# A change to a kernel

A Trainium2 kernel in Tile for eight cores. Each change is traced through the code before it is run; then its result is given, and at the end why.

## The inputs

From the reference program:

~~~python
kernel_name = 'mk_macaron_d1_jaxref_r4_3ccc56'
~~~

The reference program's inputs, by name, type and shape, before any split over the cores:

~~~text
L0_attn_x: bfloat16 [8, 512, 256]
L0_attn_wq_w: bfloat16 [256, 256]
L0_attn_wk_w: bfloat16 [256, 256]
L0_attn_wv_w: bfloat16 [256, 256]
L0_attn_q_norm_w: bfloat16 [256]
L0_attn_k_norm_w: bfloat16 [256]
L0_attn_alpha_w: bfloat16 [1, 16384]
L0_attn_theta_w: bfloat16 [1, 16384]
L0_attn_eta_w: bfloat16 [1, 16384]
L0_attn_mem_w0: bfloat16 [512, 256]
L0_attn_mem_w1: bfloat16 [256, 512]
L0_attn_mem_ln_w: bfloat16 [256]
L0_ffn_router_w: bfloat16 [256, 8]
L0_ffn_router_b: bfloat16 [8]
L0_ffn_sw1: bfloat16 [256, 512]
L0_ffn_sb1: bfloat16 [512]
L0_ffn_sw2: bfloat16 [512, 256]
L0_ffn_sb2: bfloat16 [256]
L0_ffn_rw1: bfloat16 [8, 256, 512]
L0_ffn_rb1: bfloat16 [8, 512]
L0_ffn_rw2: bfloat16 [8, 512, 256]
L0_ffn_rb2: bfloat16 [8, 256]
~~~

## The kernel

This version passes the check below. Parts that the changes do not touch are left out, as marked.

~~~python
from concourse import mybir
from concourse.masks import make_identity
BF = mybir.dt.bfloat16
F32 = mybir.dt.float32
I32 = mybir.dt.int32
ALU = mybir.AluOpType
ACT = mybir.ActivationFunctionType
AX = mybir.AxisListType.X
G8 = [list(range(8))]
AXES = ("core_a", "core_b", "hbm")
NCH = 8
MAGIC = 1585592812.0 + 30000.0
# ... lines 13 to 19 left out
def kernel(tc, ins, outs):
    nc = tc.nc
    out = outs[0]
    I = lambda n: ins["L0_" + n][:]
    V, S, P, T = nc.vector, nc.scalar, nc.gpsimd, nc.tensor
    with tc.sbuf_pool(name="const", bufs=1) as cp, tc.sbuf_pool(name="wk", bufs=1) as wk, \
            tc.sbuf_pool(name="wk2", bufs=2) as wk2, tc.sbuf_pool(name="sm", bufs=2) as sm, \
            tc.psum_pool(name="ps", bufs=1) as pp:
        UPT = ["hps", "ysum"]
        def ct(shape, dt, name):
# ... lines 30 to 69 stand in the diff
        V.memset(onesD[:], 1.0 / 256)
        onesf = ct([128, 128], F32, "onesf")
        V.memset(onesf[:], 1.0)
        ones1 = ct([1, 128], BF, "ones1")
        V.memset(ones1[:], 1.0)
# ... lines 75 to 78 left out
        mhalf = ct([128, 1], F32, "mhalf")
        V.memset(mhalf[:], -0.5)
        phalf = ct([128, 1], F32, "phalf")
        V.memset(phalf[:], 0.5)
        def rsq(dst, src, scale, eps, n):
# ... lines 84 to 167 stand in the diff
            mx = sm.tile([128, 8], F32, name="mx")
# ... lines 169 to 175 stand in the diff
            den = sm.tile([128, 8], F32, name="den")
            V.tensor_scalar(out=den[:], in0=th[:], scalar1=-1.0, scalar2=1.0, op0=ALU.mult, op1=ALU.add)
            V.reciprocal(den[:], den[:])
            ex = sm.tile([128, 8], F32, name="ex")
# ... lines 180 to 218 stand in the diff
        nrm_all = [ct([128, 8, 2], F32, f"nrm{t}") for t in range(NCH)]
        dln_all = [ct([128, 8, 2], F32, f"dln{t}") for t in range(NCH)]
        kk_all = [ct([128, 2048], BF, f"kka{t}") for t in range(NCH)]
        kT_all = [t_[:, 0:1024].rearrange("p (k R n) -> p k R n", k=2, R=8) for t_ in kk_all]
        ktm_all = [t_[:, 1024:2048].rearrange("p (b d) -> p b d", b=4) for t_ in kk_all]
# ... lines 224 to 229 left out
        fX = [kk_all[j][:].rearrange("p (R d) -> p R d", R=8) for j in range(4)]
        shared = [t_[:] for t_ in nrm_all + dln_all + kk_all + yr + dyT_all + dytm_all + sc_all + [fW0, fW1]]
        X1 = ct([128, 4, 256], F32, "X1")
        ktm = ct([128, 4, 256], BF, "ktm")
# ... lines 234 to 237 left out
        xn2Ts = ct([128, 4, 2, 128], BF, "xn2Ts")
        beta = ct([128, 8], F32, "beta")
        eta = ct([128, 8], F32, "eta")
        cth = ct([128, 8], F32, "cth")
        with tc.collective(replica_groups=G8, shared_outs=shared, sems=70) as cc:
            semi = [0]
            def bc(dst, src, acq, **kw):
                s_ = cc.sems[semi[0]]
                semi[0] += 1
                n = cc.remote_dma_broadcast_einops(dst, src, remote_sem=s_, **kw)
                cc.wait_inc(s_, n, acquire=[acq])
            def rms_a(nm, j, dn):
                ps = dn([128, 256], F32, "pj")
                for k in range(2):
                    T.matmul(ps[:], lhsT=xn2Ts[:, j, k, :], rhs=wT[nm][:, k, :], start=(k == 0), stop=(k == 1))
                th = wk.tile([128, 256], F32, name="pth")
                S.activation(th[:], ps[:], ACT.Tanh, scale=0.5)
                return ps, th
            def rms_b(ps, th):
                u = sm.tile([128, 256], F32, name="pu_")
                V.scalar_tensor_tensor(out=u[:], in0=th[:], scalar=1.0, in1=ps[:], op0=ALU.add, op1=ALU.mult)
                return u
            def rms_c(u):
                ms = sm.tile([128, 1], F32, name="ms")
                jk = wk.tile([128, 256], BF, name="junk")
                S.activation(jk[:], u[:], ACT.Square, accum_out=ms[:])
                return ms
            def rms_d(ms):
                r = sm.tile([128, 1], F32, name="pr")
                rsq(r[:], ms[:], 1.0 / 256, 4e-6, 1)
                return r
# ... lines 269 to 387 stand in the diff
            eh = 1e-6
            import struct
            bits = struct.unpack("<I", struct.pack("<f", eh))[0]
            hi_ = struct.unpack("<f", struct.pack("<I", bits & 0xFFFF0000))[0]
            V.memset(epsr[:], eh - hi_)
            V.memset(epsr[0:1], hi_)
            E = None
            Sx = lnS = None
            clip = None
            HAs = hps = None
            def b2_(a):
# ... lines 399 to 407 stand in the diff
                ct_ = cth[:, t:t + 1]
                last = t == NCH - 1
                kTt = kT_all[t]
                if t == 0:
                    hps = pp.tile([128, 512], F32, name="hps", tag="hps")
                    for h in range(2):
                        for k in range(2):
                            T.matmul(hps[64 * h:64 * h + 64, 0:256], lhsT=Wb[:, 64 * k:64 * k + 64], rhs=kTt[:, k, 4 * h:4 * h + 4, :].rearrange("p b n -> p (b n)"), start=(k == 0), stop=(k == 1))
                    Hc = hps[:, 0:256]
                else:
                    Hs = wk2.tile([128, 256], F32, name="Hs")
                    V.scalar_tensor_tensor(out=Hs[:], in0=hps[:, 256:512], scalar=clip[:], in1=HAs[:], op0=ALU.mult, op1=ALU.add)
                    Hc = Hs[:]
                    Wn = wk2.tile([128, 512], BF, name="Wb")
                    V.scalar_tensor_tensor(out=Wn[:, 256:512], in0=gp[:, 256:512], scalar=clip[:], in1=A[:, 256:512], op0=ALU.mult, op1=ALU.add)
                tT = wk2.tile([128, 256], F32, name="tT")
                S.activation(tT[:], Hc, ACT.Tanh, scale=0.5)
                uT = wk2.tile([128, 256], BF, name="uT")
                V.scalar_tensor_tensor(out=uT[:], in0=tT[:], scalar=1.0, in1=Hc, op0=ALU.add, op1=ALU.mult)
                W1T = Wb if t == 0 else Wn
                ysend = wk2.tile([128, 8, 2, 64], BF, name="ysend")
# ... lines 429 to 445 left out
                if t > 0:
# ... lines 447 to 454 left out
                    lnS, Wb, lnM = lnSn, Wn, lnN
# ... lines 456 to 471 left out
                V.tensor_tensor(out=L2[:], in0=cln[:], in1=lnM[:], op=ALU.mult)
                ncln = sm.tile([128, 2], F32, name="ncln")
                V.tensor_scalar(out=ncln[:], in0=cln[:], scalar1=-1.0, scalar2=None, op0=ALU.mult)
                LA = wk.tile([128, 2, 64], F32, name="LA")
                L2b = wk.tile([128, 2, 128], BF, name="L2b")
                cVK = wk.tile([128, 2, 64], F32, name="cVK")
                for k in range(2):
                    V.tensor_scalar(out=LA[:, k, :], in0=VK[:, t, k, :], scalar1=cln[:, k:k + 1], scalar2=None, op0=ALU.mult)
                    S.activation(L2b[:, k, :], onesD[:], ACT.Copy, scale=L2[:, k:k + 1])
                if t > 0:
                    S.activation(cG[:, 256:512], gp[:, 256:512], ACT.Copy, scale=clip[:])
                    Mn = wk2.tile([128, 512], F32, name="M")
                    P.tensor_tensor(out=Mn[:], in0=A[:], in1=cG[:], op=ALU.add)
                    if E is None:
                        Sn = cG
                    else:
                        Sn = wk2.tile([128, 512], F32, name="Sn")
                        P.tensor_tensor(out=Sn[:], in0=E[:], in1=cG[:], op=ALU.add)
                    Sx, M = Sn, Mn
                sg = wk2.tile([128, 256], F32, name="sg")
                V.tensor_scalar(out=sg[:], in0=t2[:], scalar1=0.5, scalar2=0.5, op0=ALU.mult, op1=ALU.add)
                htm = wk2.tile([128, 4, 2, 64], BF, name="htm")
# ... lines 494 to 500 stand in the diff
                yv = ysum[:, 0:128].rearrange("p (k n) -> p k n", k=2)
                y2 = wk.tile([128, 2, 64], BF, name="y2")
                S.activation(y2[:], yv, ACT.Square)
                lay = wk.tile([128, 2, 64], BF, name="lay")
                V.tensor_tensor(out=lay[:], in0=LA[:], in1=yv, op=ALU.mult)
                T.matmul(S1, lhsT=onesD[:], rhs=y2[:, 0, :], start=False, stop=False)
                T.matmul(S1, lhsT=onesD[:], rhs=y2[:, 1, :], start=False, stop=True)
                for k in range(2):
                    T.matmul(S2, lhsT=L2b[:, k, :], rhs=y2[:, k, :], start=(k == 0), stop=(k == 1))
                for k in range(2):
                    T.matmul(S3, lhsT=onesD[:], rhs=lay[:, k, :], start=(k == 0), stop=(k == 1))
                L2y = wk.tile([128, 2, 64], F32, name="L2y")
# ... lines 513 to 519 stand in the diff
                V.scalar_tensor_tensor(out=q2[:], in0=q1[:], scalar=-1.0 / (RC * RC), in1=S1, op0=ALU.mult, op1=ALU.mult)
                V.scalar_tensor_tensor(out=q3[:], in0=q2[:], scalar=RP, in1=q2[:], op0=ALU.add, op1=ALU.mult)
                V.scalar_tensor_tensor(out=r[:], in0=q3[:], scalar=RQ, in1=z0[:], op0=ALU.add, op1=ALU.mult)
                p_, r2, q_, r3, t_ = map(st64, ("p_", "r2", "q_", "r3", "t_"))
                u1 = wk.tile([128, 2, 64], F32, name="u1")
                u2 = wk.tile([128, 2, 64], F32, name="u2")
                V.tensor_tensor(out=p_[:], in0=r[:], in1=S2, op=ALU.mult)
                V.tensor_tensor(out=r2[:], in0=r[:], in1=r[:], op=ALU.mult)
                P.tensor_tensor(out=u2[:], in0=LA[:], in1=b2_(r[:]), op=ALU.mult)
                V.tensor_tensor(out=q_[:], in0=p_[:], in1=S3, op=ALU.subtract)
                V.tensor_tensor(out=r3[:], in0=r2[:], in1=r[:], op=ALU.mult)
                V.tensor_tensor(out=u1[:], in0=L2y[:], in1=b2_(r2[:]), op=ALU.mult)
                V.tensor_tensor(out=t_[:], in0=q_[:], in1=r3[:], op=ALU.mult)
                V.tensor_tensor(out=u1[:], in0=u2[:], in1=u1[:], op=ALU.subtract)
                v_ = wk.tile([128, 2, 64], F32, name="v_")
                V.tensor_tensor(out=v_[:], in0=b2_(t_[:]), in1=yv, op=ALU.mult)
                dyT = wk.tile([128, 2, 64], BF, name="dyT")
                V.tensor_tensor(out=dyT[:], in0=v_[:], in1=u1[:], op=ALU.add)
                dva, dma = dyT_all[t % 2], dytm_all[t % 2]
                bc(dva[:], dyT[:], dva[:], repeat="R p k f -> S p k R f")
                tpd = pp.tile([128, 512], BF, name="tpd", tag="misc")
                for k in range(2):
                    T.transpose(tpd[0:64, 128 * k:128 * k + 128], dyT[:, k, :], ident[:])
                dytm = wk.tile([64, 256], BF, name="dytm")
                S.copy(dytm[:], tpd[0:64, 0:256])
                bc(dma[:], dytm[:], dma[:], repeat="R (a b) f -> S (R a) b f", sizes=dict(b=4))
                a_ = wk2.tile([128, 4, 64], F32, name="a_")
                V.scalar_tensor_tensor(out=a_[:], in0=sgv, scalar=1.0, in1=htm[:, :, 0, :], op0=ALU.subtract, op1=ALU.mult)
                ds = wk2.tile([128, 4, 64], F32, name="ds")
                P.tensor_tensor(out=ds[:], in0=sgv, in1=a_[:], op=ALU.subtract)
                P.tensor_copy(htm[:, :, 1, :], htm[:, :, 0, :])
                A = wk2.tile([128, 512], F32, name="A")
                lnA = sm.tile([128, 2], F32, name="lnA")
                if t == 0:
                    E = lnE = None
                    S.activation(A[:], M[:], ACT.Copy, scale=be_)
                    V.tensor_scalar(out=lnA[:], in0=lnM[:], scalar1=be_, scalar2=None, op0=ALU.mult)
                else:
                    E = wk.tile([128, 512], F32, name="E")
                    lnE = sm.tile([128, 2], F32, name="lnE")
                    S.activation(E[:], Sx[:], ACT.Copy, scale=et_)
# ... lines 561 to 570 stand in the diff
                        for h in range(2):
                            for k in range(2):
                                T.matmul(hps[64 * h:64 * h + 64, c:c + 256], lhsT=src[:, 64 * k:64 * k + 64], rhs=kTn[:, k, 4 * h:4 * h + 4, :].rearrange("p b n -> p (b n)"), start=(k == 0), stop=(k == 1))
                    Ab = wk2.tile([128, 128], BF, name="Ab")
                    V.tensor_copy(Ab[:], A[:, 0:128])
                    hmm(Ab, 0)
                    HAs = wk2.tile([128, 256], F32, name="HAs")
                    S.copy(HAs[:], hps[:, 0:256])
                yh = wk.tile([128, 2, 64], F32, name="yh")
                V.tensor_tensor(out=yh[:], in0=b2_(r[:]), in1=yv, op=ALU.mult)
                dsend = sm.tile([128, 2], F32, name="dsend")
                e1 = wk.tile([128, 2, 64], F32, name="e1")
                for k in range(2):
                    V.scalar_tensor_tensor(out=e1[:, k, :], in0=yh[:, k, :], scalar=ncln[:, k:k + 1], in1=cVK[:, k, :], op0=ALU.mult, op1=ALU.add)
                for k in range(2):
                    e2 = wk.tile([128, 64], F32, name="e2")
                    V.scalar_tensor_tensor(out=e2[:], in0=e1[:, k, :], scalar=1.0, in1=yh[:, k, :], op0=ALU.mult, op1=ALU.mult, accum_out=dsend[:, k:k + 1])
                dhp = pp.tile([128, 2, 256], F32, name="dhp", tag="yp0")
                dh = dhp[:, 0, :].rearrange("p (b n) -> p b n", n=64)
                dv = dva[:].rearrange("p k R (a b) -> p k b (R a)", b=4)
                for b in range(4):
                    for k in range(2):
                        T.matmul(dh[:, b, :], lhsT=dv[:, k, b], rhs=Wb[:, 128 + 64 * k:192 + 64 * k], start=(k == 0), stop=(k == 1))
# ... lines 594 to 598 left out
                jk = wk2.tile([128, 256], BF, name="gjunk")
                for k in range(2):
                    for b in range(4):
                        T.matmul(gp[:, 128 + 64 * k:192 + 64 * k], lhsT=dma[:, b, 128 * k:128 * k + 128], rhs=htm[:, b, 0, :], start=(b == 0), stop=(b == 3))
                S.activation(jk[:, 128:256], gp[:, 128:256], ACT.Square, accum_out=nsend[:, 0:1])
                for k in range(2):
                    for b in range(4):
                        T.matmul(gp[:, 64 * k:64 * k + 64], lhsT=ktm_all[t][:, b, 128 * k:128 * k + 128], rhs=dH[:, b, :], start=(b == 0), stop=(b == 3))
                S.activation(jk[:, 0:128], gp[:, 0:128], ACT.Square, accum_out=nsend[:, 1:2])
                bc(nrm_all[t][:], nsend[:], nrm_all[t][:], repeat="R p f -> S p R f")
                if not last:
                    Gb = wk2.tile([128, 128], BF, name="Gb")
                    V.tensor_copy(Gb[:], gp[:, 0:128])
                red = sm.tile([128, 2], F32, name="red")
                V.reduce_sum(out=red[:], in_=dln_all[t][:].rearrange("p R c -> p c R"), axis=AX)
                dq = sm.tile([128, 1], F32, name="dq")
                dqj = sm.tile([128, 2], F32, name="dqj")
                V.scalar_tensor_tensor(out=dqj[:], in0=red[:], scalar=1.0, in1=red[:], op0=ALU.mult, op1=ALU.mult, accum_out=dq[:])
                if not last:
                    hmm(Gb, 256)
                tps = pp.tile([128, 32], F32, name="tps", tag="misc")
                T.matmul(tps[:, 16:17], lhsT=onesf[:], rhs=dq[:], start=True, stop=True)
# ... lines 621 to 635 stand in the diff
            V.scalar_tensor_tensor(out=lnN[:], in0=red[:], scalar=clip[:], in1=lnA[:], op0=ALU.mult, op1=ALU.add)
            Wb, lnM = Wn, lnN
            bc(fW0[:], Wb[:, 0:128].rearrange("p (k n) -> p k n", k=2), fW0[:], repeat="R p k f -> S p k R f")
            bc(fW1[:], Wb[0:64, 256:512], fW1[:], repeat="R (a b) f -> S (R a) b f", sizes=dict(b=4))
            lnd = wk.tile([128, 2, 128], F32, name="lnd")
            lnp = pp.tile([128, 512], F32, name="lnp", tag="misc")
            for k in range(2):
                V.tensor_scalar(out=lnd[:, k, :], in0=ident[:], scalar1=lnM[:, k:k + 1], scalar2=None, op0=ALU.mult)
                T.matmul(lnp[:, 128 * k:128 * k + 128], lhsT=onesf[:], rhs=lnd[:, k, :], start=True, stop=True)
# ... lines 645 to 674 stand in the diff
~~~

## The check

Each version is built for the chip and then run in the instruction-level simulator with its race detector on. The run must end, and the outputs must be finite and agree with the reference within bounds. A version can fail by a data race, a semaphore race, a deadlock, NaN or inf, wrong values, a read of memory that it has not written, or a refusal by the build. The simulator fills memory that was never written with NaN and refuses most reads of bytes that still belong to an earlier tile. Tile gives a tile its slot at its first write; tiles of one tag take their slots in the order in which the code first writes them, while other ready work may be reordered; a deadlock over slots is found when the kernel is built.

## Change 1, to the kernel above

~~~diff
--- before.py
+++ after.py
@@ -30,40 +30,48 @@
             return cp.tile(shape, dt, name=name)
         X0 = ct([128, 4, 256], BF, "X0")
         nc.sync.dma_start(out=X0[:], in_=I("attn_x")[0].rearrange("(j p) d -> p j d", p=128))
+        warm = ct([128, 1], F32, "warm")
+        V.memset(warm[:], 0.0)
+        S.activation(warm[:], warm[:], ACT.Gelu)
         rw = ct([128, 2, 8], BF, "rw")
         nc.sync.dma_start(out=rw[:], in_=I("ffn_router_w").rearrange("(k p) e -> p k e", p=128))
         rbr = ct([1, 8], BF, "rbr")
         nc.sync.dma_start(out=rbr[:], in_=I("ffn_router_b").unsqueeze(0))
         b1raw = ct([36, 128], BF, "b1raw")
+        b2 = ct([9, 256], BF, "b2")
         nc.sync.dma_start(out=b1raw[0:32], in_=I("ffn_rb1").rearrange("e (m p) -> (e m) p", p=128))
-        nc.sync.dma_start(out=b1raw[32:36], in_=I("ffn_sb1").rearrange("(m p) -> m p", p=128))
-        b2 = ct([9, 256], BF, "b2")
-        nc.sync.dma_start(out=b2[0:8], in_=I("ffn_rb2"))
-        nc.sync.dma_start(out=b2[8:9], in_=I("ffn_sb2").unsqueeze(0))
+        nc.scalar.dma_start(out=b1raw[32:36], in_=I("ffn_sb1").rearrange("(m p) -> m p", p=128))
+        nc.scalar.dma_start(out=b2[0:8], in_=I("ffn_rb2"))
+        nc.scalar.dma_start(out=b2[8:9], in_=I("ffn_sb2").unsqueeze(0))
         w1 = [ct([128, 2, 512], BF, f"w1_{e}") for e in range(9)]
         w2 = [ct([128, 4, 256], BF, f"w2_{e}") for e in range(9)]
+        wraw = {nm: ct([128, 2, 256], BF, f"w{nm}raw") for nm in ("q", "k", "v")}
+        m0raw = ct([64, 256], BF, "m0raw")
+        m1raw = ct([128, 2, 64], BF, "m1raw")
+        aw = ct([128, 3, 256], BF, "aw")
+        nraw = ct([1, 2, 256], BF, "nraw")
+        lnraw = ct([2, 128], BF, "lnraw")
+        def load_w(nm):
+            nc.sync.dma_start(out=wraw[nm][:], in_=I(f"attn_w{nm}_w").rearrange("(k p) h -> p k h", p=128))
         for e in range(9):
             s1 = I("ffn_rw1")[e] if e < 8 else I("ffn_sw1")
             s2 = I("ffn_rw2")[e] if e < 8 else I("ffn_sw2")
             nc.sync.dma_start(out=w1[e][:], in_=s1.rearrange("(k p) h -> p k h", p=128))
             nc.sync.dma_start(out=w2[e][:], in_=s2.rearrange("(k p) h -> p k h", p=128))
-        wraw = {}
-        for nm in ("q", "k", "v"):
-            wraw[nm] = ct([128, 2, 256], BF, f"w{nm}raw")
-            nc.sync.dma_start(out=wraw[nm][:], in_=I(f"attn_w{nm}_w").rearrange("(k p) h -> p k h", p=128))
-        m0raw = ct([64, 256], BF, "m0raw")
-        nc.sync.dma_start(out=m0raw[:], in_=I("attn_mem_w0"))
-        m1raw = ct([128, 2, 64], BF, "m1raw")
-        nc.sync.dma_start(out=m1raw[:], in_=I("attn_mem_w1").rearrange("(k p) h -> p k h", p=128))
-        aw = ct([128, 3, 256], BF, "aw")
-        for i, nm in enumerate(("alpha", "eta", "theta")):
-            for h in range(2):
-                nc.sync.dma_start(out=aw[64 * h:64 * h + 64, i, :], in_=I(f"attn_{nm}_w")[0].rearrange("(n d) -> n d", d=256))
-        nraw = ct([1, 2, 256], BF, "nraw")
-        nc.sync.dma_start(out=nraw[:, 0, :], in_=I("attn_q_norm_w").unsqueeze(0))
-        nc.sync.dma_start(out=nraw[:, 1, :], in_=I("attn_k_norm_w").unsqueeze(0))
-        lnraw = ct([2, 128], BF, "lnraw")
-        nc.sync.dma_start(out=lnraw[:], in_=I("attn_mem_ln_w").rearrange("(k p) -> k p", p=128))
+            if e == 1:
+                for i, nm in enumerate(("alpha", "eta", "theta")):
+                    for h in range(2):
+                        nc.scalar.dma_start(out=aw[64 * h:64 * h + 64, i, :], in_=I(f"attn_{nm}_w")[0].rearrange("(n d) -> n d", d=256))
+                nc.scalar.dma_start(out=nraw[:, 0, :], in_=I("attn_q_norm_w").unsqueeze(0))
+                nc.scalar.dma_start(out=nraw[:, 1, :], in_=I("attn_k_norm_w").unsqueeze(0))
+                nc.scalar.dma_start(out=lnraw[:], in_=I("attn_mem_ln_w").rearrange("(k p) -> k p", p=128))
+            if e == 4:
+                load_w("k")
+                load_w("v")
+            if e == 6:
+                nc.sync.dma_start(out=m0raw[:], in_=I("attn_mem_w0"))
+                nc.sync.dma_start(out=m1raw[:], in_=I("attn_mem_w1").rearrange("(k p) h -> p k h", p=128))
+        load_w("q")
         ident = ct([128, 128], BF, "ident")
         make_identity(nc, ident[:])
         onesD = ct([128, 128], BF, "onesD")
@@ -84,84 +92,82 @@
             tmp = sm.tile([128, n], F32, name=f"rsq{n}")
             V.tensor_scalar(out=tmp[:], in0=src, scalar1=scale, scalar2=eps, op0=ALU.mult, op1=ALU.add)
             P.tensor_tensor(out=dst, in0=tmp[:], in1=mhalf[:].broadcast_to((128, n)), op=ALU.pow)
-        def tp(dst, src, k, m, eng):
-            t_ = pp.tile([128, 512], BF, name="tpp", tag=UPT[eng])
+        class Cyc:
+            def __init__(self, tags):
+                self.tags, self.i = tags, 0
+            def __call__(self, shape, dt, name):
+                self.i += 1
+                return pp.tile(shape, dt, name=name, tag=self.tags[self.i % len(self.tags)])
+        pro_up, pro_dn = Cyc(["bu0", "bu1", "hps", "ysum"]), Cyc(["bd", "yp0", "yp1", "misc"])
+        def tp(dst, src, k, m, q=pro_dn):
+            t_ = q([128, 512], BF, "tpp")
             T.transpose(t_[0:m, 0:k], src, ident[0:k, 0:k])
-            (S.copy if eng else V.tensor_copy)(dst, t_[0:m, 0:k])
+            V.tensor_copy(dst, t_[0:m, 0:k])
         b1 = ct([128, 36], F32, "b1")
-        tp(b1[:], b1raw[:], 36, 128, 0)
-        wT = {}
-        for nm in ("q", "k", "v"):
-            wT[nm] = ct([128, 2, 256], BF, f"w{nm}T")
-            for a in range(2):
-                for b in range(2):
-                    tp(wT[nm][:, a, 128 * b:128 * b + 128], wraw[nm][:, b, 128 * a:128 * a + 128], 128, 128, b)
+        wT = {nm: ct([128, 2, 256], BF, f"w{nm}T") for nm in ("q", "k", "v")}
         lnM = ct([128, 2], F32, "lnM0")
-        tp(lnM[:], lnraw[:], 2, 128, 0)
         nbc = ct([128, 2, 256], F32, "nbc")
-        nps = pp.tile([128, 512], F32, name="nps", tag=UPT[0])
-        T.matmul(nps[:], lhsT=ones1[:], rhs=nraw[:].rearrange("o a d -> o (a d)"), start=True, stop=True)
-        V.tensor_copy(nbc[:].rearrange("p a d -> p (a d)"), nps[:])
         Wb = wk2.tile([128, 512], BF, name="Wb")
         M = wk2.tile([128, 512], F32, name="M")
-        for k in range(2):
-            tp(Wb[:, 64 * k:64 * k + 64], m0raw[:, 128 * k:128 * k + 128], 64, 128, 0)
-            dupw = sm.tile([128, 2, 64], BF, name="dupw")
-            V.tensor_copy(dupw[:], m1raw[:, k, :].unsqueeze(1).broadcast_to((128, 2, 64)))
-            tp(Wb[:, 256 + 128 * k:384 + 128 * k], dupw[:].rearrange("p a b -> p (a b)"), 128, 128, 1)
-        V.tensor_copy(Wb[:, 128:256], m1raw[:].rearrange("p a b -> p (a b)"))
-        V.tensor_copy(M[:], Wb[:])
-        def layernorm(X, split, res):
+        def prep_w(nm):
+            for a in range(2):
+                t_ = pro_dn([128, 256], BF, "tpp")
+                for b in range(2):
+                    T.transpose(t_[:, 128 * b:128 * b + 128], wraw[nm][:, b, 128 * a:128 * a + 128], ident[:])
+                V.tensor_copy(wT[nm][:, a, :], t_[:])
+        def prep_misc():
+            tp(lnM[:], lnraw[:], 2, 128)
+            nps = pro_dn([128, 512], F32, "nps")
+            T.matmul(nps[:], lhsT=ones1[:], rhs=nraw[:].rearrange("o a d -> o (a d)"), start=True, stop=True)
+            V.tensor_copy(nbc[:].rearrange("p a d -> p (a d)"), nps[:])
+        def prep_mem():
+            for k in range(2):
+                tp(Wb[:, 64 * k:64 * k + 64], m0raw[:, 128 * k:128 * k + 128], 64, 128)
+                dupw = sm.tile([128, 2, 64], BF, name="dupw")
+                P.tensor_copy(dupw[:], m1raw[:, k, :].unsqueeze(1).broadcast_to((128, 2, 64)))
+                tp(Wb[:, 256 + 128 * k:384 + 128 * k], dupw[:].rearrange("p a b -> p (a b)"), 128, 128)
+            P.tensor_copy(Wb[:, 128:256], m1raw[:].rearrange("p a b -> p (a b)"))
+            P.tensor_copy(M[:], Wb[:])
+        xTs = ct([128, 4, 2, 128], BF, "xTs")
+        wE = [ct([128, 9], F32, f"wE{j}") for j in range(4)]
+        def ln_a(X):
             st = sm.tile([128, 6], F32, name="st")
             V.bn_stats(out=st[:], in_=X)
             mv = sm.tile([128, 2], F32, name="mv")
             V.bn_aggr(out=mv[:], in_=st[:])
             rstd = sm.tile([128, 1], F32, name="rstd")
             rsq(rstd[:], mv[:, 1:2], 1.0, 1e-5, 1)
-            yield
+            return mv, rstd
+        def ln_b(X, mv, rstd):
             nmr = sm.tile([128, 1], F32, name="nmr")
             V.scalar_tensor_tensor(out=nmr[:], in0=mv[:, 0:1], scalar=-1.0, in1=rstd[:], op0=ALU.mult, op1=ALU.mult)
             hi = sm.tile([128, 256], BF, name="hi")
             V.tensor_scalar(out=hi[:], in0=X, scalar1=rstd[:], scalar2=nmr[:], op0=ALU.mult, op1=ALU.add)
-            res.append(hi)
-            if split:
-                xf = wk.tile([128, 256], F32, name="xf")
-                P.tensor_scalar(out=xf[:], in0=X, scalar1=rstd[:], scalar2=nmr[:], op0=ALU.mult, op1=ALU.add)
-                lo = sm.tile([128, 256], BF, name="lo")
-                P.tensor_tensor(out=lo[:], in0=xf[:], in1=hi[:], op=ALU.subtract)
-                res.append(lo)
-            yield
-        class Cyc:
-            def __init__(self, tags):
-                self.tags, self.i = tags, 0
-            def __call__(self, shape, dt, name):
-                self.i += 1
-                return pp.tile(shape, dt, name=name, tag=self.tags[self.i % len(self.tags)])
-        def ffn_block(X, acc, fin, up, dn):
-            res = []
-            yield from layernorm(X, True, res)
-            hi, lo = res
+            return nmr, hi
+        def pre(j, X, acc, up, dn):
+            mv, rstd = ln_a(X)
+            yield
+            nmr, hi = ln_b(X, mv, rstd)
+            xf = wk.tile([128, 256], F32, name="xf")
+            P.tensor_scalar(out=xf[:], in0=X, scalar1=rstd[:], scalar2=nmr[:], op0=ALU.mult, op1=ALU.add)
+            lo = wk.tile([128, 256], BF, name="lo")
+            P.tensor_tensor(out=lo[:], in0=xf[:], in1=hi[:], op=ALU.subtract)
+            yield
             tp_ = up([128, 4, 128], BF, "tpx")
             for k in range(2):
                 T.transpose(tp_[:, k, :], hi[:, 128 * k:128 * k + 128], ident[:])
+            for k in range(2):
                 T.transpose(tp_[:, 2 + k, :], lo[:, 128 * k:128 * k + 128], ident[:])
-            xT = wk2.tile([128, 4, 128], BF, name="xT")
-            S.copy(xT[:], tp_[:])
-            yield 'P'
+            S.copy(xTs[:, j], tp_[:, 0:2])
+            xl = wk.tile([128, 2, 128], BF, name="xl")
+            V.tensor_copy(xl[:], tp_[:, 2:4])
+            yield
             lgp = dn([128, 8], F32, "lgp")
-            for k in range(4):
-                T.matmul(lgp[:], lhsT=xT[:, k, :], rhs=rw[:, k % 2, :], start=(k == 0), stop=False)
+            for k in range(2):
+                T.matmul(lgp[:], lhsT=xTs[:, j, k, :], rhs=rw[:, k, :], start=(k == 0), stop=False)
+            for k in range(2):
+                T.matmul(lgp[:], lhsT=xl[:, k, :], rhs=rw[:, k, :], start=False, stop=False)
             T.matmul(lgp[:], lhsT=ones1[:], rhs=rbr[:], start=False, stop=True)
-            def upmm(e):
-                u_ = up([128, 4, 128], F32, "up")
-                for m in range(4):
-                    for k in range(2):
-                        T.matmul(u_[:, m, :], lhsT=w1[e][:, k, 128 * m:128 * m + 128], rhs=xT[:, k, :], start=(k == 0), stop=(k == 1))
-                h1 = wk2.tile([128, 4, 128], BF, name="h1", tag="h1")
-                for m in range(4):
-                    S.activation(h1[:, m, :], u_[:, m, :], ACT.Gelu, bias=b1[:, 4 * e + m:4 * e + m + 1])
-                return h1
-            h1 = upmm(0)
             yield
             lg = sm.tile([128, 8], F32, name="lg")
             V.tensor_copy(lg[:], lgp[:])
@@ -169,7 +175,7 @@
             V.max(out=mx[:], in_=lg[:])
             d = sm.tile([128, 8], F32, name="d")
             V.tensor_scalar(out=d[:], in0=lg[:], scalar1=mx[:, 0:1], scalar2=None, op0=ALU.subtract)
-            yield 'P'
+            yield
             th = sm.tile([128, 8], F32, name="th")
             S.activation(th[:], d[:], ACT.Tanh, scale=0.5)
             yield
@@ -180,39 +186,49 @@
             V.scalar_tensor_tensor(out=ex[:], in0=th[:], scalar=1.0, in1=den[:], op0=ALU.add, op1=ALU.mult)
             sme = sm.tile([128, 1], F32, name="sme")
             V.reduce_sum(out=sme[:], in_=ex[:], axis=AX)
-            yield
             V.tensor_scalar(out=sme[:], in0=sme[:], scalar1=2.0, scalar2=None, op0=ALU.mult)
             V.reciprocal(sme[:], sme[:])
             V.scalar_tensor_tensor(out=ex[:], in0=lg[:], scalar=mx[:, 1:2], in1=ex[:], op0=ALU.is_ge, op1=ALU.mult)
-            w = sm.tile([128, 9], F32, name="w")
+            w = wE[j]
             V.memset(w[:, 8:9], 0.5)
             V.tensor_scalar(out=w[:, 0:8], in0=ex[:], scalar1=sme[:], scalar2=None, op0=ALU.mult)
             wb = sm.tile([128, 9], BF, name="wb")
             V.tensor_copy(wb[:], w[:])
-            yield 'P'
+            yield
             wTp = dn([128, 128], BF, "wTp")
             T.transpose(wTp[0:9, :], wb[:], ident[:])
-            yield
             wTs = sm.tile([9, 128], BF, name="wTs")
             V.tensor_copy(wTs[:], wTp[0:9, :])
-            yield 'P'
+            yield
             bp = dn([128, 256], F32, "bp")
             T.matmul(bp[:], lhsT=wTs[:], rhs=b2[:], start=True, stop=True)
-            prev = None
-            for e in range(10):
-                yield
-                if e == 0:
-                    V.tensor_tensor(out=acc, in0=bp[:], in1=X, op=ALU.add)
-                else:
-                    V.scalar_tensor_tensor(out=(fin if e == 9 else acc), in0=d_[:], scalar=w[:, e - 1:e], in1=acc, op0=ALU.mult, op1=ALU.add)
-                if e < 9:
-                    yield 'P'
-                    hn = upmm(e + 1) if e < 8 else None
-                    d_ = dn([128, 256], F32, "dn")
-                    for m in range(4):
-                        T.matmul(d_[:], lhsT=h1[:, m, :], rhs=w2[e][:, m, :], start=(m == 0), stop=(m == 3))
-                    h1 = hn
-            yield
+            V.tensor_tensor(out=acc, in0=bp[:], in1=X, op=ALU.add)
+            yield
+        def up_u(j, e, up, tag):
+            u_ = up([128, 4, 128], F32, "up")
+            for m in range(4):
+                for k in range(2):
+                    T.matmul(u_[:, m, :], lhsT=w1[e][:, k, 128 * m:128 * m + 128], rhs=xTs[:, j, k, :], start=(k == 0), stop=(k == 1))
+            h1 = wk2.tile([128, 4, 128], BF, name="h1", tag=tag)
+            for m in range(4):
+                S.activation(h1[:, m, :], u_[:, m, :], ACT.Gelu, bias=b1[:, 4 * e + m:4 * e + m + 1])
+            return h1
+        def dn_u(e, h1, dn):
+            d_ = dn([128, 256], F32, "dn")
+            for m in range(4):
+                T.matmul(d_[:], lhsT=h1[:, m, :], rhs=w2[e][:, m, :], start=(m == 0), stop=(m == 3))
+            return d_
+        def acc_u(j, e, d_, acc, fin):
+            V.scalar_tensor_tensor(out=(fin if e == 8 else acc), in0=d_[:], scalar=wE[j][:, e:e + 1], in1=acc, op0=ALU.mult, op1=ALU.add)
+        def experts(j, acc, fin, up, dn, tag="h1"):
+            h1 = up_u(j, 0, up, tag)
+            for e in range(9):
+                yield "P"
+                hn = up_u(j, e + 1, up, tag) if e < 8 else None
+                d_ = dn_u(e, h1, dn)
+                h1 = hn
+                yield "D"
+                acc_u(j, e, d_, acc, fin)
         def run(g):
             for _ in g:
                 pass
@@ -269,119 +285,191 @@
             def rms_e(widx, r, u, dst):
                 V.scalar_tensor_tensor(out=dst, in0=u[:], scalar=r[:], in1=nbc[:, widx, :], op0=ALU.mult, op1=ALU.mult)
             def kv_block(j, up, dn):
-                res = []
-                yield from layernorm(X1[:, j, :], False, res)
-                hi = res[0]
+                X = X1[:, j, :]
+                mv, rstd = ln_a(X)
+                yield "XD"
+                nmr, hi = ln_b(X, mv, rstd)
+                yield "P"
                 tp_ = up([128, 2, 128], BF, "tpx2")
                 for k in range(2):
                     T.transpose(tp_[:, k, :], hi[:, 128 * k:128 * k + 128], ident[:])
                 S.copy(xn2Ts[:, j], tp_[:])
+                yield "D"
                 dots = sm.tile([128, 3], F32, name="dots")
                 for i in range(3):
                     junk = sm.tile([128, 256], BF, name="junk2")
                     V.scalar_tensor_tensor(out=junk[:], in0=hi[:], scalar=1.0, in1=aw[:, i, :], op0=ALU.mult, op1=ALU.mult, accum_out=dots[:, i:i + 1])
-                yield 'P'
+                yield "P"
                 ps, th = rms_a("k", j, dn)
-                yield
+                yield "XD"
                 u = rms_b(ps, th)
-                dps = dn([128, 2, 3], F32, "dps")
+                yield "P"
+                ms = rms_c(u)
+                kps = up([128, 512], F32, "kps")
+                dps = kps[:, 256:262].rearrange("p (a b) -> p a b", b=3)
                 for h in range(2):
                     T.matmul(dps[:, h, :], lhsT=hm[:, h, :], rhs=dots[:], start=True, stop=True)
-                yield
-                ms = rms_c(u)
+                ps = kps[:, 0:256].rearrange("p (a b) -> p a b", b=128)
+                for k in range(2):
+                    for kk in range(2):
+                        T.matmul(ps[:, k, :], lhsT=wT["v"][:, kk, 128 * k:128 * k + 128], rhs=xn2Ts[:, j, kk, :], start=(kk == 0), stop=(kk == 1))
+                th = wk.tile([128, 2, 128], F32, name="vth")
+                S.activation(th[:], ps, ACT.Tanh, scale=0.5)
+                yield "XD"
+                r = rms_d(ms)
                 sc = sm.tile([128, 2, 3], F32, name="sc")
-                V.tensor_copy(sc[:], dps[:])
+                V.tensor_copy(sc[:], dps)
                 scs = sm.tile([128, 2, 2], F32, name="scs")
                 V.tensor_copy(scs[:], sc[:, :, 0:2])
-                yield
                 bc(sc_all[j][:], scs[:].rearrange("p h i -> p (h i)"), sc_all[j][:], repeat="R p f -> S p R f")
-                r = rms_d(ms)
-                pss = []
-                ps = up([128, 2, 128], F32, "pv")
-                for k in range(2):
-                    for kk in range(2):
-                        T.matmul(ps[:, k, :], lhsT=wT["v"][:, kk, 128 * k:128 * k + 128], rhs=xn2Ts[:, j, kk, :], start=(kk == 0), stop=(kk == 1))
-                th = sm.tile([128, 2, 128], F32, name="vth")
-                S.activation(th[:], ps[:], ACT.Tanh, scale=0.5)
-                yield
+                vv = wk.tile([128, 2, 128], F32, name="vv")
+                V.scalar_tensor_tensor(out=vv[:], in0=th[:], scalar=1.0, in1=ps, op0=ALU.add, op1=ALU.mult)
+                yield "XD"
                 rms_e(1, r, u, ktm[:, j, :])
-                vv = sm.tile([128, 2, 128], F32, name="vv")
-                V.scalar_tensor_tensor(out=vv[:], in0=th[:], scalar=1.0, in1=ps[:], op0=ALU.add, op1=ALU.mult)
-                yield 'P'
+                for h in range(2):
+                    t = 2 * j + h
+                    bc(ktm_all[t], ktm[64 * h:64 * h + 64, j, :], ktm_all[t], repeat="R (a b) f -> S (R a) b f", sizes=dict(b=4))
+                yield "P"
                 t_ = up([128, 2, 128], BF, "tpk")
                 for k in range(2):
                     T.transpose(t_[:, k, :], ktm[:, j, 128 * k:128 * k + 128], ident[:])
                 S.copy(kTo[:, 2 * j:2 * j + 2].rearrange("p c k n -> p k c n"), t_[:].rearrange("p k (c n) -> p k c n", n=64))
-                yield
+                yield "XD"
                 for h in range(2):
                     t = 2 * j + h
                     bc(kT_all[t], kTo[:, t], kT_all[t], repeat="R p k f -> S p k R f")
-                    bc(ktm_all[t], ktm[64 * h:64 * h + 64, j, :], ktm_all[t], repeat="R (a b) f -> S (R a) b f", sizes=dict(b=4))
                 for k in range(2):
                     V.scalar_tensor_tensor(out=VK[:, 2 * j:2 * j + 2, k, :], in0=vv[:, k, :].rearrange("p (c n) -> p c n", n=64), scalar=0.5, in1=kTo[:, 2 * j:2 * j + 2, k, :], op0=ALU.mult, op1=ALU.subtract)
                 be = sm.tile([128, 4], F32, name="be")
                 V.reduce_sum(out=be[:], in_=sc_all[j][:].rearrange("p R c -> p c R"), axis=AX)
-                yield 'P'
+                yield "P"
                 tht = sm.tile([128, 4], F32, name="tht")
                 S.activation(tht[:], be[:], ACT.Tanh, scale=0.5 / 8)
                 tht2 = sm.tile([128, 2], F32, name="tht2")
                 S.activation(tht2[:], sc[:, :, 2], ACT.Tanh, scale=0.5)
-                yield
+                yield "XD"
                 tv = tht[:].rearrange("p (h i) -> p i h", i=2)
                 V.tensor_scalar(out=beta[:, 2 * j:2 * j + 2], in0=tv[:, 0], scalar1=-0.5, scalar2=0.5, op0=ALU.mult, op1=ALU.add)
                 V.tensor_scalar(out=eta[:, 2 * j:2 * j + 2], in0=tv[:, 1], scalar1=0.5, scalar2=0.5, op0=ALU.mult, op1=ALU.add)
                 c0 = 0.5 * 0.01 * 2.0 / 131072.0
                 V.tensor_scalar(out=cth[:, 2 * j:2 * j + 2], in0=tht2[:], scalar1=c0, scalar2=c0, op0=ALU.mult, op1=ALU.add)
-                yield
             def q_block(j, up, dn):
                 ps, th = rms_a("q", j, dn)
-                yield
+                yield "XD"
                 u = rms_b(ps, th)
-                yield
+                yield "P"
                 ms = rms_c(u)
-                yield
+                yield "XD"
                 r = rms_d(ms)
-                yield
+                yield "XD"
                 rms_e(0, r, u, qtm[:, j, :])
                 qb = sm.tile([128, 256], BF, name="qb")
                 V.tensor_copy(qb[:], qtm[:, j, :])
                 P.tensor_tensor(out=qtm[:, j, :], in0=qtm[:, j, :], in1=X1[:, j, :], op=ALU.add)
-                yield 'P'
+                yield "P"
                 t_ = up([128, 2, 128], BF, "tpq")
                 for k in range(2):
                     T.transpose(t_[:, k, :], qb[:, 128 * k:128 * k + 128], ident[:])
                 S.copy(qT[:, j], t_[:])
-                yield
-            pro_up, pro_dn = Cyc(["bu0", "bu1", "hps", "ysum"]), Cyc(["bd", "yp0", "misc"])
-            run(ffn_block(X0[:, 0, :], X1[:, 0, :], X1[:, 0, :], pro_up, pro_dn))
-            run(kv_block(0, pro_up, pro_dn))
-            bg_up, bg_dn = Cyc(["bu0", "bu1"]), Cyc(["bd"])
-            def bg_all():
-                for j in range(1, 4):
-                    yield from ffn_block(X0[:, j, :], X1[:, j, :], X1[:, j, :], bg_up, bg_dn)
-                    yield from kv_block(j, bg_up, bg_dn)
-                    yield "mark%d" % j
-                for j in range(4):
-                    yield "P"
-                    yield from q_block(j, bg_up, bg_dn)
-            bgen = bg_all()
-            marks = set()
-            nxt = ["D"]
-            def pump(n, cls=None):
+            class Thread:
+                def __init__(self, gens):
+                    self.gens, self.i, self.kind = gens, 0, None
+                    self.win = -1
+                    self.fresh()
+                def fresh(self):
+                    if self.i < len(self.gens):
+                        self.g, self.kind, self.need = self.gens[self.i]
+                    else:
+                        self.g, self.kind, self.need = None, None, None
+                def ready(self, cls=None):
+                    if self.g is None or (self.need is not None and not done[self.need]):
+                        return False
+                    if "X" in self.kind and self.win == cur[0]:
+                        return False
+                    return cls is None or cls in self.kind
+                def step(self):
+                    self.win = cur[0]
+                    try:
+                        self.kind = next(self.g)
+                        self.need = None
+                    except StopIteration:
+                        done[self.i_name()] = True
+                        self.i += 1
+                        self.fresh()
+                def i_name(self):
+                    return self.names[self.i]
+            done = {}
+            cur = [0]
+            def window():
+                cur[0] += 1
+            def thread(items):
+                for n, _, _, _ in items:
+                    done.setdefault(n, False)
+                th_ = Thread.__new__(Thread)
+                th_.names = [n for n, _, _, _ in items]
+                Thread.__init__(th_, [(g, k, need) for _, g, k, need in items])
+                return th_
+            def pump(th_, cls=None, n=1):
                 for _ in range(n):
-                    if cls and nxt[0] != cls:
+                    if not th_.ready(cls):
                         return
+                    th_.step()
+            def finish(name, *ths):
+                while not done[name]:
+                    window()
+                    for th_ in ths:
+                        if not done[name]:
+                            pump(th_)
+            bg_up, bg_dn, bg_k = Cyc(["bu0"]), Cyc(["bd"]), Cyc(["bu1"])
+            def blk(j):
+                return X1[:, j, :]
+            man = tc.manual_schedule()
+            man.__enter__()
+            pres = [pre(j, X0[:, j, :], blk(j), pro_up, pro_dn) for j in range(4)]
+            tp(b1[:], b1raw[:], 36, 128)
+            for _ in range(3):
+                next(pres[0])
+            next(pres[1])
+            run(pres[0])
+            def chain(gs):
+                for g in gs:
+                    yield from g
+            plist = chain(pres[1:])
+            E0 = experts(0, blk(0), blk(0), pro_up, pro_dn, "h1")
+            E1 = experts(1, blk(1), blk(1), pro_up, pro_dn, "h1b")
+            next(E0)
+            for e in range(9):
+                for _ in range(2):
                     try:
-                        m_ = next(bgen)
+                        next(E0)
                     except StopIteration:
-                        return
-                    if m_ and m_.startswith("mark"):
-                        marks.add(m_)
-                        m_ = None
-                    nxt[0] = m_ or "D"
-            def pump_until(mark):
-                while mark not in marks:
-                    pump(1)
+                        pass
+                for _ in range(4):
+                    next(plist, None)
+                if e == 2:
+                    next(E1)
+                if e > 2:
+                    next(E1)
+                    next(E1)
+                if e == 3:
+                    prep_misc()
+                if e == 6:
+                    prep_w("k")
+                if e == 7:
+                    prep_w("v")
+                if e == 8:
+                    prep_mem()
+            K0 = kv_block(0, pro_up, pro_dn)
+            for _ in K0:
+                next(E1, None)
+            run(E1)
+            run(plist)
+            prep_w("q")
+            Et = thread([("f2", experts(2, blk(2), blk(2), bg_up, bg_dn), "P", None), ("f3", experts(3, blk(3), blk(3), bg_up, bg_dn), "P", None)])
+            Kt = thread([("k1", kv_block(1, bg_k, bg_k), "D", None), ("q0", q_block(0, bg_k, bg_k), "P", None),
+                         ("k2", kv_block(2, bg_k, bg_k), "D", "f2"), ("q1", q_block(1, bg_k, bg_k), "P", None),
+                         ("q2", q_block(2, bg_k, bg_k), "P", None), ("k3", kv_block(3, bg_k, bg_k), "D", "f3"),
+                         ("q3", q_block(3, bg_k, bg_k), "P", None)])
             epsr = ct([2, 64], BF, "epsr")
             ones2b = ct([2, 128], BF, "ones2b")
             V.memset(ones2b[:], 1.0)
@@ -399,9 +487,6 @@
                 return a.unsqueeze(1).broadcast_to((128, 2, 64))
             def st64(n):
                 return wk.tile([128, 64], F32, name=n)
-            NP = [5, 2, 4, 2]
-            man = tc.manual_schedule()
-            man.__enter__()
             for t in range(NCH):
                 be_ = beta[:, t:t + 1]
                 et_ = eta[:, t:t + 1]
@@ -494,7 +579,11 @@
                 sgv = sg[:].rearrange("p (b n) -> p b n", n=64)
                 Hpv = Hsb[:].rearrange("p (b n) -> p b n", n=64)
                 V.tensor_tensor(out=htm[:, :, 0, :], in0=sgv, in1=Hpv, op=ALU.mult)
-                pump(NP[0])
+                window()
+                pump(Et, "D")
+                pump(Et, "P")
+                pump(Kt, None, 2)
+                pump(Et, "D")
                 ysum = pp.tile([128, 512], F32, name="ysum", tag="ysum")
                 for r_ in range(8):
                     T.matmul(ysum[:, 0:128], lhsT=ident[:], rhs=yr[t % 2][:, r_, :], start=(r_ == 0), stop=(r_ == 7))
@@ -513,7 +602,9 @@
                 for k in range(2):
                     S.activation(L2y[:, k, :], yv[:, k, :], ACT.Copy, scale=L2[:, k:k + 1])
                 S.activation(cVK[:], VK[:, t], ACT.Copy, scale=ct_)
-                pump(NP[1], "P")
+                window()
+                pump(Et, "P")
+                pump(Kt, "P")
                 z0, q1, q2, q3, r = map(st64, ("z0", "q1", "q2", "q3", "r"))
                 V.tensor_scalar(out=z0[:].bitcast(I32), in0=S1.bitcast(I32), scalar1=-0.5, scalar2=MAGIC, op0=ALU.mult, op1=ALU.add)
                 V.tensor_tensor(out=q1[:], in0=z0[:], in1=z0[:], op=ALU.mult)
@@ -561,10 +652,13 @@
                     V.tensor_scalar(out=lnE[:], in0=lnS[:], scalar1=et_, scalar2=None, op0=ALU.mult)
                     V.scalar_tensor_tensor(out=A[:], in0=M[:], scalar=be_, in1=E[:], op0=ALU.mult, op1=ALU.add)
                     V.scalar_tensor_tensor(out=lnA[:], in0=lnM[:], scalar=be_, in1=lnE[:], op0=ALU.mult, op1=ALU.add)
-                pump(NP[2])
+                window()
+                pump(Et, "D")
+                pump(Et, "P")
+                pump(Kt, None, 2)
                 if not last:
                     if t % 2 == 1:
-                        pump_until("mark%d" % (t // 2 + 1))
+                        finish("k%d" % (t // 2 + 1), Kt, Et)
                     kTn = kT_all[t + 1]
                     hps = pp.tile([128, 512], F32, name="hps", tag="hps")
                     def hmm(src, c):
@@ -621,15 +715,17 @@
                 T.matmul(tps[:, 0:16], lhsT=onesf[:], rhs=nrm_all[t][:].rearrange("p R c -> p (R c)"), start=True, stop=True)
                 for b in range(4):
                     T.matmul(gp[:, 256:512], lhsT=htm[:, b].rearrange("p a n -> p (a n)"), rhs=dma[:, b, :], start=(b == 0), stop=(b == 3))
+                window()
+                pump(Et, "D")
+                pump(Et, "P")
+                pump(Kt, "P")
                 tot = sm.tile([128, 1], F32, name="tot")
                 V.reduce_sum(out=tot[:], in_=tps[:, 0:17], axis=AX)
                 P.tensor_tensor(out=tot[:], in0=tot[:], in1=phalf[:], op=ALU.pow)
                 V.tensor_scalar(out=tot[:], in0=tot[:], scalar1=1e-6, scalar2=1.0, op0=ALU.add, op1=ALU.max)
                 clip = sm.tile([128, 1], F32, name="clip")
                 V.reciprocal(clip[:], tot[:])
-                pump(NP[3], 'P')
-            pump(1000)
-            man.__exit__(None, None, None)
+            finish("q3", Kt, Et)
             Wn = wk2.tile([128, 512], BF, name="Wb")
             V.scalar_tensor_tensor(out=Wn[:], in0=gp[:], scalar=clip[:], in1=A[:], op0=ALU.mult, op1=ALU.add)
             lnN = sm.tile([128, 2], F32, name="lnN")
@@ -645,30 +741,44 @@
             lnb = wk.tile([128, 256], F32, name="lnb")
             V.tensor_copy(lnb[:], lnp[:, 0:256])
             w0v = fW0[:].rearrange("p k R (a b) -> p k b (R a)", b=4)
-            t_up, t_dn = Cyc(["bu0", "bu1", "hps", "ysum"]), Cyc(["bd", "yp0", "yp1", "misc"])
+            t_up, t_dn = Cyc(["bu0", "bu1", "hps"]), Cyc(["bd", "yp0", "yp1"])
+            r_ps = Cyc(["misc", "ysum"])
             X2 = qtm
-            for j in range(4):
-                hp = t_up([128, 4, 128], F32, "hq")
+            def read(j):
+                hp = r_ps([128, 4, 128], F32, "hq")
                 for b in range(4):
                     for k in range(2):
                         T.matmul(hp[:, b, :], lhsT=w0v[:, k, b], rhs=qT[:, j, k, :], start=(k == 0), stop=(k == 1))
                 th = wk2.tile([128, 4, 128], F32, name="qth")
                 S.activation(th[:], hp[:], ACT.Tanh, scale=0.5)
+                yield
                 uq = wk2.tile([128, 4, 128], BF, name="uq")
                 V.scalar_tensor_tensor(out=uq[:], in0=th[:], scalar=1.0, in1=hp[:], op0=ALU.add, op1=ALU.mult)
-                yq = t_dn([128, 256], F32, "yq")
+                yq = r_ps([128, 256], F32, "yq")
                 for b in range(4):
                     T.matmul(yq[:], lhsT=uq[:, b, :], rhs=fW1[:, b, :], start=(b == 0), stop=(b == 3))
-                ysb = wk.tile([128, 256], F32, name="ysb")
-                V.tensor_tensor(out=ysb[:], in0=yq[:], in1=lnb[:], op=ALU.mult)
+                yield
                 jk = wk.tile([128, 256], BF, name="junk")
                 ms = sm.tile([128, 1], F32, name="ms")
                 S.activation(jk[:], yq[:], ACT.Square, accum_out=ms[:])
-                rq = sm.tile([128, 1], F32, name="pr")
-                rsq(rq[:], ms[:], 1.0 / 256, 4e-6, 1)
+                ysb = wk.tile([128, 256], F32, name="ysb")
+                V.tensor_tensor(out=ysb[:], in0=yq[:], in1=lnb[:], op=ALU.mult)
+                yield
+                rq = rms_d(ms)
+                yield
                 V.scalar_tensor_tensor(out=X2[:, j, :], in0=ysb[:], scalar=rq[:], in1=qtm[:, j, :], op0=ALU.mult, op1=ALU.add)
+                yield
+                yield from pre(j, X2[:, j, :], blk(j), r_ps, r_ps)
+            rd = [read(j) for j in range(4)]
+            run(rd[0])
             for j in range(4):
                 xo = sm.tile([128, 256], BF, name="xo")
-                run(ffn_block(X2[:, j, :], X1[:, j, :], xo[:], t_up, t_dn))
+                for i, _ in enumerate(experts(j, blk(j), xo[:], t_up, t_dn)):
+                    if j < 3 and i % 2:
+                        next(rd[j + 1], None)
+                        next(rd[j + 1], None)
+                if j < 3:
+                    run(rd[j + 1])
                 bc(fX[j], xo[:], fX[j], repeat="R p f -> S p R f")
                 nc.sync.dma_start(out=out[:, 128 * j:128 * j + 128, :].rearrange("R p d -> p R d"), in_=fX[j])
+            man.__exit__(None, None, None)
~~~

### Trace

1. Hunks in order.
 - Loads: new `warm`; some loads move to `nc.scalar.dma_start`; loads of `wraw`, `aw`, `nraw`, `lnraw`, `m0raw`, `m1raw` are reordered.
 - Prep: `tp` takes a PSUM tag from `pro_dn`; `prep_w`, `prep_misc`, `prep_mem` become functions.
 - FFN: `ffn_block` splits into `pre`, `up_u`, `dn_u`, `acc_u`, `experts`; new `xTs`, `wE`, `xl`, tag `h1b`.
 - `kv_block`: `dps` and `ps` share one tile `kps`; the `ktm_all` broadcast moves earlier.
 - `Thread`, `pump` and `finish` replace the marks; `tc.manual_schedule()` opens before the prologue.
 - Loop: pump points change; the last one precedes `tot`.
 - Tail: `read(j)` with tags misc/ysum interleaves with `experts`; the manual schedule closes at the end.

2. Loads. Every removed `dma_start` has a counterpart. `b1raw[0:32]` on sync and `[32:36]` on scalar are disjoint rows, as are `b2[0:8]` and `b2[8:9]`. `load_w("k")` and `("v")` run at e == 4, `("q")` after the loop, `aw`/`nraw`/`lnraw` at e == 1, memory weights at e == 6. `warm` is memset before its in-place Gelu. The two queues have no mutual order, but Tile puts a semaphore on each consumer.

3. Prep. Is each prepared tile written before its first read in the now fixed order? `tp(b1...)` precedes `E0`. `prep_misc` at e == 3 writes `lnM` and `nbc`; `nbc` is first read by `rms_e` in `K0`. `prep_w("k")` and `("v")` run at e == 6 and 7, before `K0`; `prep_w("q")` runs before the first `q_block`. `prep_mem` at e == 8 fills `Wb` columns 0:128 (two 64s), 128:256, 256:512 (two 128s), then `M`, before t = 0. GpSimd's new copies read only `m1raw` and `Wb`, both SBUF, so the rule that GpSimd has no PSUM access is kept.

4. Prologue slots. With eight PSUM tags of one buffer and a fixed order, a tile whose last reader comes after the next writer of its tag could stall the schedule. `pro_dn` has four tags. In `pre`, `lgp` outlives one yield; `tpx`, `wTp`, `bp` are read in their own step. `pres[1]` enters having done step 1 of nine. The loop takes four steps per e: e = 0 gives 2–5; e = 1 gives 6–9; e = 2 ends `pres[1]` and does `pres[2]` 1–4. There `lgp` stays open; e = 3 first runs `E0` with one `dn` tile, then `pres[2]` step 5 reads `lgp`. One intervening allocation out of four is safe. `pres[3]` steps 4 and 5 both fall in e = 5.

5. Does `E1` start too early? Its first `next` is at e == 2, after `pres[1]` wrote `xTs[:, 1]`, `wE[1]` and `acc`. Two nexts in e = 3..8 complete experts 0–5. `E0` gets 1 + 18 nexts: the last raises StopIteration inside the `try`, after `acc_u` for e = 8. So `X1[:, 0]` is final before `K0`.

6. `h1` buffers. `hn = up_u(j, e + 1...)` takes the second slot before `dn_u(e, h1...)`; the next `up_u` needs the slot `dn_u` just read. Two slots of `wk2` suffice, and `E1` has its own `h1b`. Had both shared `h1`, four would be needed.

7. `K0` with `E1`. After K0 steps 1–6, `E1` does up7/dn6, acc6, up8/dn7, acc7, dn8, acc8. `rms_a` takes a `dn` tile in step 5, read in step 6; only dn8 lies between. `kps` (step 7) is read in step 8, when `E1` is exhausted. `next(E1, None)` and `run(E1)` tolerate exhaustion.

8. `kps`. Columns 0:256 are `ps`, 256:262 `dps`: 1048 bytes of one 2 KiB bank. The `dps` groups close before the `ps` groups begin, and each `k` pair closes before the next starts, so a start that clears the bank's written-bits loses no open sum; the Trainium skill's PSUM page says bits, not data, are cleared. ScalarE reads `ps`, then VectorE reads `dps` and `ps`. A same-bank read pair would collide, as that page warns, but Tile serializes two engines on one bank of one tile. The same closes `S.copy(xTs[:, j], tp_[:, 0:2])` beside `V.tensor_copy(xl[:], tp_[:, 2:4])`.

9. Background on single tags. `Kt` uses `bu1` for both up and dn: tpx2 is read in its step; `ps` is taken, then read by `rms_b` before `kps`; `kps` is fully read by `sc` and `vv` before `tpk`. `q_block`: `ps`, `rms_b`, then `tpq`. `Et` uses `bu0` inside one step; `bd` is held from `dn_u` to `acc_u`, with the next `dn_u` after. The single-buffer `pth`, `vth`, `vv` belong to this one sequential thread.

10. Can `finish` loop for ever or leave data unwritten? Each turn calls `window()` and pumps both threads. k2 needs f2, k3 needs f3; `Et` has no need, so it advances. At t = 1, 3, 5 it ends k1, k2, k3 before `kTn = kT_all[t + 1]` and the next beta/eta/cth columns. `finish("q3")` implies all earlier names, f3 through k3. q2 reads `X1[:, 2]` after f2, because k2 required f2.

11. Semaphores. `kv_block` still calls `bc` five times (sc, two ktm, two kT), each with its own `cc.sems[semi[0]]`, in an order identical on all cores. The `ktm` broadcasts follow `rms_e` writing `ktm[:, j, :]` in the same step.

12. Tail. `r_ps` alternates ysum, misc: hp, yq, tpx, lgp, wTp, bp make six, an even count. hp is read by `uq` before tpx; yq by Square and `ysb` before lgp; lgp by `lg` before bp. Another chain never interleaves on these tags. `t_up`/`t_dn` use the other six tags, whose loop tiles have been read. `rd[j + 1]` receives up to 18 nexts against 14 yields, then `run`. It writes `xTs[:, j+1]`, `wE[j+1]`, `X1[:, j+1]`, disjoint from block j. `X1[:, j]` is reused as accumulator after `q_block` read it, and `pre` writes `acc` before `experts` reads it. `fX[j]` is sent from data depending on `fW0`, `fW1`, after all reads of `kk_all[0..3]`.

13. Values and space. Router sum, weights, bias, nine experts and `fin` at e == 8 match the removed code; five `lgp` matmuls form one group. SBUF: +2048 (`xTs`), +2048 (`h1b`), −2048 (`xT`), −2048 (`vth` and `vv` moved to one buffer), `lo`/`xl` even, `wE` and `warm` a few hundred bytes less `w`. Net growth is small; the total is not printed.

14. Forecast. No fault survives. The riskiest place is the fixed-order reuse of single-buffer PSUM tags, above all `bu1` for all of `Kt`, closed by `rms_b(ps, th)` standing before the `kps` allocation and by `vv` reading `ps` before `tpk`. The version is expected to pass; the residue lies in omitted lines and unprinted space.

Verdict before the run: it passes the check (chance of passing: 80 in 100).

### Result

The version passed the check.

## Why change 1 passed

A near version deadlocked:

~~~text
concourse.bass_interp.DeadlockException: Deadlock detected!
Tile mv_310 (needed by I-311, InstBNStatsAggregate from kernel.py::137) is waiting for a slot of tag 'mv' (without tag= or offset=, a tile's tag is its name) of pool 'sm' (bufs=2); all of that tag's slots are held by mv_294, mv_302.
If the tiles on a line above must be live at the same time, raise bufs= for their tag or give some of them another tag.
Core 0, ins I-314, InstTensorScalarPtr from kernel.py::93 deadlocked waiting for instruction I-311, InstBNStatsAggregate from kernel.py::137 to complete in instruction I-314
[cut]
~~~

From that version to this one (the hunks that bear on the fault; 4 others are left out):

~~~diff
--- before.py
+++ after.py
@@ -429,7 +430,10 @@
             for _ in range(3):
                 next(pres[0])
-            for g in pres[1:]:
-                next(g)
+            next(pres[1])
             run(pres[0])
+            def chain(gs):
+                for g in gs:
+                    yield from g
+            plist = chain(pres[1:])
             E0 = experts(0, blk(0), blk(0), pro_up, pro_dn, "h1")
             E1 = experts(1, blk(1), blk(1), pro_up, pro_dn, "h1b")
@@ -441,8 +445,6 @@
                     except StopIteration:
                         pass
-                if e < 4:
-                    for _ in range(3):
-                        for g in pres[1:2] if e < 3 else pres[2:3]:
-                            next(g, None)
+                for _ in range(4):
+                    next(plist, None)
                 if e == 2:
                     next(E1)
~~~

The riskiest spot is the prologue's use of the two-slot `sm` tags `mv` and `rstd`. `ln_a` writes both, but the last reader of `mv` (`nmr` in `ln_b`) and that of `rstd` (`xf` in `pre`) come only after a yield, so a started `pre` keeps one slot of each.

The near version ran `for g in pres[1:]: next(g)`. By then `pres[0]` had taken three nexts, so its second step, with `ln_b` and `xf`, had freed its slots. The loop then started three `pre` generators, and no `ln_b` of theirs comes before the expert loop. The message matches: `mv_310`, written by I-311, waits while `mv_294` and `mv_302` hold both slots. These are the tiles of `pres[1]` and `pres[2]`, the blocks started earlier whose `ln_b` has not yet come. I-314, `rsq`'s `tensor_scalar` reading `mv`, waits behind I-311. The readers that would free a slot stand later in the order.

The deciding rule comes from the message and the check's text, with the fixed order of `tc.manual_schedule()`: a slot is taken at first write, tiles of one tag are first written in code order, and a tag has `bufs` slots.

The passing version starts only `next(pres[1])`, then `plist = chain(pres[1:])` finishes one block before starting the next; `next(plist, None)` first reaches `ln_b` of `pres[1]`. `plist` ends at e = 6, before `K0` calls `ln_a`. One `mv` is open at a time.

On a chip. No chip run of this version is shown, and a pass in the simulator leaves that open.

The trace in hindsight. The forecast was right. Steps 4, 7, 9 and 12 decided it for the PSUM tags, and their counts hold: 26 remaining `plist` steps end within the 36 offered, and `K0`'s `rms_a` tile meets only dn8. The trace never tested the two-slot `sm` tags held across a yield, which is where the near version broke; step 4 noted that `pres[1]` enters with one step done but weighed PSUM only.

One step is false. Step 6 says "four would be needed" had both expert chains shared `h1`: the most live at once is three, the current block's `h1` and `hn` plus the other block's one waiting `h1`.

The pass settles the doubt over unprinted SBUF space. Step 13 rested on that unprinted total.

To carry over. When generators are started early or interleaved under a fixed schedule, count for every pool tag, SBUF ones included, how many started generators hold a tile across a yield before its last reader, and compare with `bufs`.
